# A change to a kernel

A Trainium2 kernel in raw Bass. Each change is traced through the code before it is run; then its result is given, and at the end why.

## The inputs

From the reference program:

~~~python
kernel_name = 'mk_decoder_postln_d1_seqx_r2_1c31dc'
~~~

The reference program's inputs, by name, type and shape:

~~~text
x: float32 [8, 512, 512]
ctx_1024: float32 [8, 512, 512]
L0_attn_qn_w: float32 [512]
L0_attn_qn_b: float32 [512]
L0_attn_q_w: float32 [512, 512]
L0_attn_q_b: float32 [512]
L0_attn_kvn_w: float32 [512]
L0_attn_kvn_b: float32 [512]
L0_attn_kv_w: float32 [512, 1024]
L0_attn_kv_b: float32 [1024]
L0_attn_out_w: float32 [512, 512]
L0_attn_out_b: float32 [512]
L0_attn_ln_w: float32 [32]
L0_attn_ln_b: float32 [32]
L0_attn_rh_w: float32 [512, 1]
L0_attn_rh_b: float32 [1]
L0_xattn_Wq: float32 [512, 512]
L0_xattn_Wk: float32 [512, 512]
L0_xattn_Wv: float32 [512, 512]
L0_ffn_cn_w1: float32 [512, 512]
L0_ffn_cn_b1: float32 [512]
L0_ffn_cn_w2: float32 [512, 256]
L0_ffn_cn_b2: float32 [256]
L0_ffn_cn_w3: float32 [256, 128]
L0_ffn_cn_b3: float32 [128]
L0_ffn_cn_w4: float32 [128, 1]
L0_ffn_cn_b4: float32 [1]
L0_ffn_gc_w1: float32 [512, 256]
L0_ffn_gc_b1: float32 [256]
L0_ffn_gc_w2: float32 [256, 128]
L0_ffn_gc_b2: float32 [128]
L0_ffn_gc_w3: float32 [128, 1]
L0_ffn_gc_b3: float32 [1]
L0_ffn_adaptive_range: float32 [1]
~~~

## The kernel

This version passes the check below. Parts that the changes do not touch are left out, as marked.

~~~python
from contextlib import ExitStack
import numpy as np
import concourse.bass as bass
from concourse import mybir
F32 = mybir.dt.float32
F32R = mybir.dt.float32r
ACT = mybir.ActivationFunctionType
ALU = mybir.AluOpType
AX_X = mybir.AxisListType.X
P = 128
B, S, D = 8, 512, 512
T = S // P
K = D // P
H, HD = 16, 32
# ... lines 15 to 17 left out
EPS = 1e-5
# ... lines 19 to 21 left out
PROJECT_DONE = (4, 8, 9, 10, 12, 14, 15, 16, 16, 16, 16, 16, 16, 16, 16, 16)
# ... lines 23 to 33 left out
ROW = 3 * HD
# ... lines 35 to 45 left out
    def next(self):
        self.n += 1
        return self.base + self.n
# ... lines 49 to 59 left out
        def sem(name):
            return ctx.enter_context(nc.semaphore("r_" + name))
# ... lines 62 to 65 left out
            self.xn = sb("xn", [P, 2, T, D])
# ... lines 67 to 78 left out
        self.x_in, self.c_in = [sem("x_in0"), sem("x_in1")], sem("c_in")
# ... lines 80 to 86 left out
        at = slice(half * K // 2, (half + 1) * K // 2)
# ... lines 88 to 90 left out
def attention_phase(nc, x, x1, w, ctx_in, w_next, ret):
    ctx = ExitStack()
    with ctx:
        def sb(name, shape, dt=F32):
            return ctx.enter_context(nc.sbuf_tensor("a_" + name, shape, dt))
        def sem(name):
            return ctx.enter_context(nc.semaphore("a_" + name))
# ... lines 98 to 121 left out
        minus_half = sb("minus_half", [P, T * HG])
# ... lines 123 to 138 left out
        with nc.sbuf_tensor("a_raw_q", [P, K, G, GQ], F32) as raw_q:
# ... lines 140 to 156 left out
        x_in, xvar_done, xrstd_done = sem("x_in"), sem("xvar_done"), sem("xrstd_done")
# ... lines 158 to 160 left out
        turned, mean_done, centred, squared = sem("turned"), sem("mean_done"), sem("centred"), sem("squared")
# ... lines 162 to 170 left out
        dve_step, pool_step = sem("dve_step"), sem("pool_step")
# ... lines 172 to 185 left out
        def run(unit):
# ... lines 187 to 190 left out
        def _(sp):
            def regroup(U, par):
# ... lines 193 to 195 left out
                for h in range(HG):
                    src = slice(h * HD, (h + 1) * HD)
# ... lines 198 to 200 left out
            def regroup_side(U, par, s):
                c = SIDES[s]
                sp.wait_ge(nTlo_done, 2 * U + s + 1)
                for h in range(HG):
                    src = slice(h * HD, (h + 1) * HD)
# ... lines 206 to 247 left out
        def _(pool):
# ... lines 249 to 259 left out
            def rotate(U, s):
# ... lines 261 to 279 left out
                nc.gpsimd.tensor_tensor(nv[:, :, :, HD // 2:HD], a0, a1, ALU.add).then_inc(turned, 1)
            def wide(a):
                return a.unsqueeze(2).broadcast_to((P, T * HG, HD))
            def centre(U, s):
                c = SIDES[s]
                pool.wait_ge(mean_done, 2 * U + s + 1)
                nc.gpsimd.tensor_tensor(n[:, c], n[:, c], wide(mean[:, c]), ALU.subtract).then_inc(centred, 1)
            def head_norm(U, s):
                c = SIDES[s]
                pool.wait_ge(var_done, 2 * U + s + 1)
                nc.gpsimd.tensor_tensor(rstd[:, c], rstd[:, c], minus_half[:, :], ALU.pow).then_inc(pool_step, 1)
# ... lines 291 to 300 left out
            def add_bias(b, t):
                pool.wait_ge(y_in, 16 * (b + 1))
                nc.gpsimd.tensor_tensor(y[:, t, :], y[:, t, :], out_bias[:, :], ALU.add).then_inc(y_biased, 1)
# ... lines 304 to 340 left out
            nc.gpsimd.tensor_tensor(ret.rstd[:, :], ret.rstd[:, :], minus_half[:, 0:T], ALU.pow).then_inc(ret.xrstd_done, 1)
        @block.vector
        def _(dve):
# ... lines 344 to 351 left out
            def x_stats(b, t):
                if t == 0:
                    dve.wait_ge(x_in, 16 * (b + 1))
# ... lines 355 to 358 left out
            def x_moments(b):
# ... lines 360 to 365 left out
                nc.vector.tensor_scalar(rstd_x[:, :], moments[:, :, 1], 1.0, EPS, ALU.mult, ALU.add).then_inc(xvar_done, 1)
            def x_radius():
                nc.vector.tensor_scalar(per_step[:, :], per_step[:, :], rh_b[:, 0:1], 0.01, ALU.add, ALU.mult).then_inc(dve_step, 1)
# ... lines 369 to 375 left out
                nc.vector.tensor_scalar(eps_next[:, :], per_step[:, :], EPS, None, ALU.mult).then_inc(dve_step, 1)
# ... lines 377 to 384 left out
            def z_low(b, t):
                at = slice(t * P, (t + 1) * P)
                dve.wait_ge(zhi_done, T * b + t + 1)
                nc.vector.tensor_tensor(zT_lo[:, :, at], bank_exp[t % 2][:, :].rearrange("p (k n) -> p k n", k=K),
                                        zT_hi[:, :, at].bitcast(F32), ALU.subtract).then_inc(zlo_done, 1)
            def save_qkv(U, g, t, bank):
                dve.wait_ge(qkv_done, T * U + t + 1)
                if t == 0:
                    if counts(U):
                        dve.wait_ge(turned, 2 * U)
                nc.vector.tensor_tensor(qk[:, t].rearrange("p h i -> p (h i)"), bank[:, 0:2 * GQ],
                                        qkv_bias[:, g, 0:2 * GQ], ALU.add)
                nc.vector.tensor_tensor(v[:, g, t, :], bank[:, 2 * GQ:3 * GQ],
                                        qkv_bias[:, g, 2 * GQ:3 * GQ], ALU.add).then_inc(qkv_saved, 1)
            def head_mean(U, s):
                c = SIDES[s]
                dve.wait_ge(turned, 2 * U + s + 1)
                nc.vector.tensor_reduce(mean[:, c], n[:, c], AX_X, ALU.add).then_inc(dve_step, 1)
                dve.wait_ge(dve_step, steps.next())
                nc.vector.tensor_scalar(mean[:, c], mean[:, c], 1.0 / HD, None, ALU.mult).then_inc(mean_done, 1)
            def head_var(U, s, first_of_batch):
# ... lines 406 to 410 left out
                nc.vector.tensor_reduce(rstd[:, c], turn[:, c, :].rearrange("p (n i) -> p n i", i=HD), AX_X, ALU.add).then_inc(dve_step, 1)
                dve.wait_ge(dve_step, steps.next())
                var = rstd[:, c].rearrange("p (t h) -> p t h", t=T)
                nc.vector.scalar_tensor_tensor(var, var, 1.0 / HD, eps_now[:, :].unsqueeze(2).broadcast_to((P, T, HG)),
                                               ALU.mult, ALU.add).then_inc(var_done, 1)
            def turn_low(U, s, bank):
                c = SIDES[s]
                dve.wait_ge(nThi_done, 2 * U + s + 1)
                nc.vector.tensor_tensor(nT_lo[:, c, :], bank[:, :], nT_hi[:, c, :].bitcast(F32),
                                        ALU.subtract).then_inc(nTlo_done, 1)
# ... lines 421 to 446 left out
            def attn_low(W, g):
                dve.wait_ge(attn_high, W + 1)
                nc.vector.tensor_tensor(attnT_lo[:, g, :], bank_o[:, :], attnT_hi[:, g, :].bitcast(F32),
                                        ALU.subtract).then_inc(attnT_done, 1)
            def add_out(b, t, bank):
                dve.wait_ge(y_biased, T * b + t + 1)
                dve.wait_ge(out_done, T * b + t + 1)
                nc.vector.tensor_tensor(y[:, t, :], bank[:, :], y[:, t, :],
                                        ALU.add).then_inc(y_sum, 1)
            def next_lower(m, half):
                raw, hi, lo = ret.split_part(m, half)
                dve.wait_ge(ret.w_high, SPLITS.index((m, half)) + 1)
                nc.vector.tensor_tensor(lo, raw, hi.bitcast(F32), ALU.subtract).then_inc(ret.w_low, 1)
            def next_stats():
                dve.wait_ge(ret.x_in[0], 16)
# ... lines 462 to 469 left out
                nc.vector.tensor_scalar(ret.rstd[:, :], ret.moments[:, :, 1], 1.0, EPS, ALU.mult, ALU.add).then_inc(ret.xvar_done, 1)
            def next_norm():
                dve.wait_ge(ret.xrstd_done, 1)
                for t in range(T):
                    nc.vector.tensor_scalar(ret.xn[:, 0, t, :], ret.xn[:, 0, t, :], ret.moments[:, t, 0:1], ret.rstd[:, t:t + 1],
                                            ALU.subtract, ALU.mult).then_inc(ret.x_done, 1)
# ... lines 476 to 532 left out
            def rotate(U, s):
# ... lines 534 to 545 left out
                nc.vector.tensor_tensor(nv[:, :, :, 0:HD // 2], a0, a1, ALU.subtract).then_inc(dve_step, 1)
# ... lines 547 to 550 left out
                nc.vector.tensor_tensor(nv[:, :, :, HD // 2:HD], a0, a1, ALU.add).then_inc(turned, 1)
            dve.wait_ge(x_in, 16)
# ... lines 553 to 595 left out
            nc.vector.tensor_tensor(wo_lo[:, :, :], raw_out, wo_hi[:, :, :].bitcast(F32), ALU.subtract).then_inc(out_low, 1)
# ... lines 597 to 623 left out
        def _(act):
            def x_norm(b, t):
# ... lines 626 to 628 left out
                nc.scalar.activation(z[:, t, :], z[:, t, :], ACT.Identity, bias=shift_x[:, t:t + 1],
                                     scale=rstd_x[:, t:t + 1]).then_inc(z_done, 1)
            def z_high(b, t):
# ... lines 632 to 635 left out
                nc.scalar.activation(zT_hi[:, :, at], bank_exp[t % 2][:, :].rearrange("p (k n) -> p k n", k=K),
                                     ACT.Copy).then_inc(zhi_done, 1)
# ... lines 638 to 641 left out
            def turn_high(U, s, bank):
# ... lines 643 to 647 left out
                nc.scalar.activation(nT_hi[:, c, :], bank[:, :], ACT.Copy).then_inc(nThi_done, 1)
            def sum_exps(U, par, i):
# ... lines 650 to 653 left out
                nc.scalar.activation(bank_max[i % NB][:, :], bank_max[i % NB][:, :], ACT.Exp,
                                     bias=neg_max[:, t, ROW + h:ROW + h + 1],
                                     accum_out=sums[:, par, t, h:h + 1]).then_inc(summed, 1)
            def save_inverse(U):
# ... lines 658 to 660 left out
                nc.scalar.activation(inverse[:, :], bank_t[0][:, :], ACT.Copy).then_inc(inverse_saved, 1)
            def save_max(U, par):
                act.wait_ge(maxrow_done, U + 1)
                for h in range(2):
                    nc.scalar.activation(stack[ROW:ROW + HG, par, h, :], bank_max[1][ROW:ROW + HG, :],
                                         ACT.Copy).then_inc(maxrow_saved, 1)
# ... lines 667 to 672 left out
            def attn_hi(W, g):
# ... lines 674 to 676 left out
                nc.scalar.activation(attnT_hi[:, g, :], bank_o[:, :], ACT.Copy).then_inc(attn_high, 1)
            def next_higher(m, half):
                raw, hi, lo = ret.split_part(m, half)
                act.wait_ge(ret.load_w, 16 * 3)
                nc.scalar.activation(hi, raw, ACT.Copy).then_inc(ret.w_high, 1)
# ... lines 682 to 707 left out
            def w_higher(k, c, g0, g1):
                raw = raw_q[:, k, g0:g1] if c == 0 else raw_kv[:, k, c - 1, g0:g1]
                return nc.scalar.activation(w_hi[:, k, g0:g1, c * GQ:(c + 1) * GQ], raw, ACT.Copy,
                                            scale=norm_wb[:, min(c, 1), k:k + 1])
# ... lines 712 to 725 left out
            nc.scalar.activation(wo_hi[:, :, :], raw_out, ACT.Copy).then_inc(out_high, 1)
# ... lines 727 to 741 left out
        def _(pe):
# ... lines 743 to 815 left out
            def project_item(b, g, m):
                U = G * b + g
                t, k = divmod(m, K)
                one = 1 if g == 0 else 2
                if k == 0:
# ... lines 821 to 829 left out
                    else:
                        pe.wait_ge(qkv_saved, T * (U + 3) + t + 1 - one)
# ... lines 832 to 859 left out
            def unit(b, g, left, more):
                U = G * b + g
                for i in range(T * HG):
# ... lines 863 to 865 left out
                    items = list(within(PROJECT_DONE, i)) if left >= 3 else []
# ... lines 867 to 909 left out
            def bias_products(g0, g1):
                for c in range(3):
                    for k in range(K):
                        src = raw_q[:, k, g0:g1] if c == 0 else raw_kv[:, k, c - 1, g0:g1]
# ... lines 914 to 950 left out
            pe.wait_ge(attnT_done, G * B)
# ... lines 952 to 974 left out
class Coupling:
    def __init__(self, nc, ctx):
        def sem(name):
            return ctx.enter_context(nc.semaphore("f_" + name))
# ... lines 979 to 997 left out
        self.x_in, self.split_low, self.last_out = sem("x_in"), sem("split_low"), sem("last_out")
# ... lines 999 to 1007 left out
def retention_phase(nc, x1, ctx_in, x2, w, ret, w_next, cou):
    with ExitStack() as ctx:
        def sb(name, shape, dt=F32):
            return ctx.enter_context(nc.sbuf_tensor("r_" + name, shape, dt))
        def sem(name):
            return ctx.enter_context(nc.semaphore("r_" + name))
        sb("room", [P, (ROOM_W + ROOM_Z + ROOM_STACK) // 4])
        part, xn, cn, stats, moments, rstd = ret.part, ret.xn, ret.cn, ret.stats, ret.moments, ret.rstd
# ... lines 1016 to 1018 left out
        minus_half = sb("minus_half", [P, T])
# ... lines 1020 to 1025 left out
        ystats, ymoments = sb("ystats", [P, T, 6]), sb("ymoments", [P, 2, T, 2])
        yrstd, yshift = sb("yrstd", [P, 2, T]), sb("yshift", [P, 2, T])
# ... lines 1028 to 1034 left out
        x_in, c_in = ret.x_in, ret.c_in
# ... lines 1036 to 1041 left out
        y_done, y_sum, x2_out = sem("y_done"), sem("y_sum"), [sem("x2_out0"), sem("x2_out1")]
        ystats_done, ymoments_done, yvar_done = sem("ystats_done"), sem("ymoments_done"), sem("yvar_done")
        yrstd_done, yshift_done, y_normed = sem("yrstd_done"), sem("yshift_done"), sem("y_normed")
        dve_step, pool_step = sem("dve_step"), sem("pool_step")
# ... lines 1046 to 1048 left out
        def a_batch(do, b, par, nxt=True):
            ages = {"now": (b, par), "next": (b + 1, 1 - par) if nxt else None}
# ... lines 1051 to 1053 left out
        def run(do, tables=lambda: None):
# ... lines 1055 to 1064 left out
        def _(sp):
            def load_in(b, par, pairs):
                if counts(32 * pairs):
                    sp.wait_ge(x2_out[par], 32 * pairs)
                sp.dma_start(xn[:, par], rows(x1, b)).then_inc(x_in[par], 16)
# ... lines 1070 to 1072 left out
            def store(b, par):
                out = rows(x2, b)
                for half in range(2):
                    at = slice(2 * half, 2 * half + 2)
                    sp.wait_ge(y_normed, T * b + 2 * half + 2)
                    sp.dma_start(out[:, at], xn[:, par, at]).then_inc(cou.last_out if b == B - 1 else x2_out[par], 16)
            for dst, src in loads:
                sp.dma_start(dst, src).then_inc(load, 16)
# ... lines 1081 to 1083 left out
            sp.wait_ge(v_done, T * B)
            sp.dma_start(cou.raw1, w_next["cn_w1"].rearrange("(k p) n -> p k n", p=P)).then_inc(cou.load_first, 16)
            sp.dma_start(cou.xn[:, :, :], rows(x2, 0)).then_inc(cou.x_in, 16)
# ... lines 1087 to 1089 left out
            for dst, src in loads_w:
                sp.dma_start(dst, src).then_inc(cou.load, 16)
# ... lines 1092 to 1096 left out
            for dst, src in loads_small:
                sp.dma_start(dst, src).then_inc(cou.load_small, 16)
            store(B - 1, 1)
            sp.wait_ge(cou.load_small, 16 * len(loads_small))
            for par in range(2):
                sp.wait_ge(x2_out[par], 32 * (B // 2 - par))
        @block.gpsimd
        def _(pool):
# ... lines 1105 to 1109 left out
            nc.gpsimd.memset(minus_half[:, :], -0.5).then_inc(pool_step, 1)
            pool.wait_ge(pool_step, steps.next())
            def x_rstd(b, par, _):
                pool.wait_ge(xvar_done, b + 1)
                nc.gpsimd.tensor_tensor(rstd[:, :], rstd[:, :], minus_half[:, :], ALU.pow).then_inc(xrstd_done, 1)
            def rotate(b, par, j):
# ... lines 1116 to 1118 left out
                nc.gpsimd.tensor_tensor(a[:, 2], a[:, 2], a[:, 3], ALU.add).then_inc(turned_kq, 1)
            def out_rstd(b, par, half):
                at = slice(2 * half, 2 * half + 2)
                pool.wait_ge(yvar_done, 2 * b + half + 1)
                nc.gpsimd.tensor_tensor(yrstd[:, par, at], yrstd[:, par, at], minus_half[:, 0:2], ALU.pow).then_inc(yrstd_done, 1)
                pool.wait_ge(yrstd_done, 2 * b + half + 1)
                nc.gpsimd.tensor_tensor(yshift[:, par, at], yshift[:, par, at], yrstd[:, par, at], ALU.mult).then_inc(yshift_done, 1)
# ... lines 1126 to 1130 left out
        def _(dve):
            steps = Steps()
            def x_stats(b, par, _):
                dve.wait_ge(x_in[par], 8 * (b - par) + 16)
# ... lines 1135 to 1142 left out
                nc.vector.tensor_scalar(rstd[:, :], moments[:, :, 1], 1.0, EPS, ALU.mult, ALU.add).then_inc(xvar_done, 1)
            def normalise_x(b, par, half):
                dve.wait_ge(xrstd_done, b + 1)
                for t in (2 * half, 2 * half + 1):
                    nc.vector.tensor_scalar(xn[:, par, t, :], xn[:, par, t, :], moments[:, t, 0:1], rstd[:, t:t + 1],
                                            ALU.subtract, ALU.mult).then_inc(x_done, 1)
            def turned(b, par, arg):
# ... lines 1150 to 1152 left out
                nc.vector.tensor_tensor(inT_lo[:, m, :, at], bank_in[m][t][:, :].rearrange("p (k n) -> p k n", k=K),
                                        inT_hi[:, m, :, at].bitcast(F32), ALU.subtract).then_inc(t_lo, 1)
# ... lines 1155 to 1173 left out
            def v_low(b, par, t):
                dve.wait_ge(v_hi_done, T * b + t + 1)
                nc.vector.tensor_tensor(v_lo[:, t, :], bank_t[t % 2][:, :], v_hi[:, t, :].bitcast(F32),
                                        ALU.subtract).then_inc(v_lo_done, 1)
# ... lines 1178 to 1186 left out
            def scores_low(b, par, mt):
                n = S - mt * P
                dve.wait_ge(s_hi_done, T * b + mt + 1)
                nc.vector.tensor_tensor(s_lo[:, mt, S - n:S], part[:, mt % 2, 0, 0:n],
                                        s_hi[:, mt, S - n:S].bitcast(F32), ALU.subtract).then_inc(s_lo_done, 1)
            def add_out(b, par, t):
                dve.wait_ge(y_done, T * b + t + 1)
                nc.vector.tensor_tensor(xn[:, par, t, :], bank_s[t % 2][:, :], xn[:, par, t, :], ALU.add).then_inc(y_sum, 1)
                dve.wait_ge(y_sum, T * b + t + 1)
                nc.vector.bn_stats(ystats[:, t, :], xn[:, par, t, :]).then_inc(ystats_done, 1)
            def out_moments(b, par, half):
# ... lines 1198 to 1204 left out
                nc.vector.tensor_scalar(yrstd[:, par, at], ymoments[:, par, at, 1], 1.0, EPS, ALU.mult, ALU.add).then_inc(yvar_done, 1)
            def next_lower(b, par, i):
                raw, sign, hi, lo = cou.splits()[i]
                dve.wait_ge(cou.split_high, i + 1)
                nc.vector.scalar_tensor_tensor(lo, raw, sign, hi.bitcast(F32), ALU.mult, ALU.subtract).then_inc(cou.split_low, 1)
            do = {"x_stats": x_stats, "x_norm": normalise_x, "turned": turned, "rotate": multiply, "kq_out": kq_low,
                  "v_out": v_low, "mask": mask_scores, "s_out": scores_low, "add": add_out,
                  "moments": out_moments, "c_split": next_lower}
            run(do, lambda: dve.wait_ge(load, 16 * len(loads)))
        @block.scalar
        def _(act):
            def turned(b, par, arg):
# ... lines 1217 to 1224 left out
                nc.scalar.activation(inT_hi[:, m, :, at], bank_in[m][t][:, :].rearrange("p (k n) -> p k n", k=K),
                                     ACT.Copy).then_inc(t_hi, 1)
# ... lines 1227 to 1234 left out
            def v_high(b, par, t):
                act.wait_ge(v_done, T * b + t + 1)
                if counts(b):
                    act.wait_ge(y_done, T * b)
                nc.scalar.activation(v_hi[:, t, :], bank_t[t % 2][:, :], ACT.Copy).then_inc(v_hi_done, 1)
            def scores_high(b, par, mt):
                n = S - mt * P
                act.wait_ge(s_masked, T * b + mt + 1)
                nc.scalar.activation(s_hi[:, mt, S - n:S], part[:, mt % 2, 0, 0:n], ACT.Copy).then_inc(s_hi_done, 1)
            def normalise_out(b, par, half):
                act.wait_ge(yshift_done, 2 * b + half + 1)
                for t in (2 * half, 2 * half + 1):
                    nc.scalar.activation(xn[:, par, t, :], xn[:, par, t, :], ACT.Identity, bias=yshift[:, par, t:t + 1],
                                         scale=yrstd[:, par, t:t + 1]).then_inc(y_normed, 1)
            def next_higher(b, par, i):
                raw, sign, hi, lo = cou.splits()[i]
                act.wait_ge(cou.load_first, 16)
                nc.scalar.activation(hi, raw, ACT.Copy, scale=sign).then_inc(cou.split_high, 1)
# ... lines 1253 to 1255 left out
        def _(pe):
# ... lines 1257 to 1261 left out
            def turn(b, par, arg):
# ... lines 1263 to 1275 left out
                src = xn[:, par, t] if m == 0 else cn[:, t]
# ... lines 1277 to 1279 left out
            def project_pair(b, par, j):
                m, half = divmod(j, 2)
                src = 1 - m
# ... lines 1283 to 1315 left out
            def weigh(b, par, t):
                at = slice(t * P, (t + 1) * P)
# ... lines 1318 to 1327 left out
                last.then_inc(y_done, 1)
            pe.wait_ge(const_done, 1)
            pe.wait_ge(ret.w_low, len(SPLITS))
            run({"pair": project_pair, "v": project_v, "turn": turn, "scores": scores, "weigh": weigh})
CYCLES = 3
STAGES = [
    ("first", "new", 0), ("l3", "run", 0), ("scale", "old", 0), ("first_out", "new", 0), ("l3_out", "run", 0),
    ("factors", "old", 0), ("first_low", "new", 0), ("first", "new", (1, 0)), ("z", "run", 0), ("first", "new", (1, 1)),
    ("couple", "run", 0), ("first", "new", 2), ("first_out", "new", 1), ("first", "new", 3),
    ("mul", "run", (1, 0)), ("mul", "run", (1, 1)), ("mix", "run", (1, 0)), ("mix", "run", (1, 1)),
    ("mul", "run", (1, 2)), ("mix", "run", (1, 2)), ("mixed", "run", (1, 0)), ("l2", "run", (1, 0)),
    ("mul", "run", (1, 3)), ("mix", "run", (1, 3)), ("mixed", "run", (1, 1)), ("l2", "run", (1, 1)),
    ("mixed", "run", (1, 2)), ("l2", "run", (1, 2)), ("mixed", "run", (1, 3)), ("l2", "run", (1, 3)),
    ("y_scale", "old", 0), ("y_scale", "old", 1), ("first_low", "new", 1), ("y", "old", 0), ("y", "old", 1), ("first_out", "new", 2), ("second", "new", 0),
    ("l2_out", "run", 1), ("y_scale", "old", 2), ("y_scale", "old", 3), ("first_out", "new", 3), ("second_out", "new", 0), ("first_low", "new", 2),
    ("l3", "run", 1), ("twist", "run", 0), ("l3_out", "run", 1), ("second", "new", 1),
    ("twist", "run", 1), ("first_low", "new", 3), ("second_out", "new", 1), ("z", "run", 1), ("gate", "new", 0),
    ("couple", "run", 1),
    ("second", "new", 2), ("gate", "new", 1), ("second", "new", 3),
    ("mul", "run", (2, 0)), ("mul", "run", (2, 1)), ("mix", "run", (2, 0)), ("mix", "run", (2, 1)),
    ("mul", "run", (2, 2)), ("mix", "run", (2, 2)), ("mixed", "run", (2, 0)), ("l2", "run", (2, 0)),
    ("mul", "run", (2, 3)), ("mix", "run", (2, 3)), ("mixed", "run", (2, 1)),
    ("l2", "run", (2, 1)), ("second_out", "new", 2), ("mixed", "run", (2, 2)), ("l2", "run", (2, 2)),
    ("mixed", "run", (2, 3)), ("l2", "run", (2, 3)), ("sums", "run", 0), ("second_out", "new", 3),
    ("y", "old", 2),
# ... lines 1353 to 1361 stand in the diff
            return ctx.enter_context(nc.sbuf_tensor("f_" + name, shape, dt))
        def sem(name):
            return ctx.enter_context(nc.semaphore("f_" + name))
        xT_hi, xT_lo = sb("xT_hi", [P, 2, K, S], F32R), sb("xT_lo", [P, 2, K, S], F32R)
        tw = sb("tw", [P, 2, K, S])
        sb("room", [P, (ROOM_Z + ROOM_STACK) // 4])
        xf, xn, xw, gw1, gw2, gw3 = cou.xf, cou.xn, cou.xw, cou.gw1, cou.gw2, cou.gw3
        w1_hi, w1_lo, w2_hi, w2_lo = cou.w1_hi, cou.w1_lo, cou.w2_hi, cou.w2_lo
        w3_hi, w3_lo, w4_hi, w4_lo = cou.w3_hi, cou.w3_lo, cou.w4_hi, cou.w4_lo
        biases, derived = cou.biases, cou.derived
        ident = sb("ident", [P, P])
        minus_half = sb("minus_half", [P, T])
# ... lines 1374 to 1384 left out
        scale, turned_rows, crossed = sb("scale", [P, 3, T]), sb("turned_rows", [P, 3, T]), sb("crossed", [P, 2, T])
        y = sb("y", [P, T, D])
        ystats, ymoments = sb("ystats", [P, T, 6]), sb("ymoments", [P, T, 2])
        yrstd, yshift = sb("yrstd", [P, T]), sb("yshift", [P, T])
# ... lines 1389 to 1392 left out
        const_done, x_in, xf_in = sem("const_done"), cou.x_in, sem("xf_in")
        twisted = sem("twisted")
        t_done, t_hi, t_lo = sem("t_done"), sem("t_hi"), sem("t_lo")
        first_done, first_hi, first_lo, first_saved = sem("first_done"), sem("first_hi"), sem("first_lo"), sem("first_saved")
        second_done, second_saved = sem("second_done"), sem("second_saved")
        mixed_done, mix_hi, mix_lo = sem("mixed_done"), sem("mix_hi"), sem("mix_lo")
        l2_done, l2_hi, l2_lo = sem("l2_done"), sem("l2_hi"), sem("l2_lo")
        l3_done, l3_hi, l3_lo = sem("l3_done"), sem("l3_hi"), sem("l3_lo")
        z_done, tanh_done, coupled = sem("z_done"), sem("tanh_done"), sem("coupled")
# ... lines 1402 to 1412 stand in the diff
            for name, _, arg in STAGES:
                if name in ("transpose", "turned") and name in do:
                    do[name](0, 0, arg)
            if "split" in do:
                for i in range(K, 9):
# ... lines 1418 to 1424 stand in the diff
                sp.wait_ge(t_done, T * b)
                if b == B - 1:
                    sp.wait_ge(cou.last_out, 32)
                sp.dma_start(xn[:, :, :], rows(x2, b)).then_inc(x_in, 16)
            def load_xf(b):
                if counts(b):
                    sp.wait_ge(yvar_done, b)
                else:
                    sp.wait_ge(cou.split_low, 9)
                sp.dma_start(xf[:, :, :], rows(x2, b)).then_inc(xf_in, 16)
            def store_y(b):
                sp.wait_ge(y_done, T * b + T)
# ... lines 1437 to 1450 stand in the diff
            nc.gpsimd.memset(ident[:, :], 0.0).then_inc(pool_step, 1)
            pool.wait_ge(pool_step, steps.next())
            nc.gpsimd.affine_select(out=ident[:, :], in_=ident[:, :], compare_op=ALU.not_equal, fill=1.0,
                                    base=0, pattern=[[-1, P]], channel_multiplier=1).then_inc(const_done, 1)
# ... lines 1455 to 1460 stand in the diff
        @block.vector
        def _(dve):
            steps = Steps()
            def lower(lo, a, hi):
                return nc.vector.tensor_tensor(lo, a, hi.bitcast(F32), ALU.subtract)
            def moments_of(stats, moments, var, done):
                step = steps.next()
                dve.wait_ge(dve_step, step)
                for t in range(T):
                    last = nc.vector.bn_aggr(moments[:, t, :], stats[:, t, :])
                last.then_inc(dve_step, 1)
                dve.wait_ge(dve_step, steps.next())
                nc.vector.tensor_scalar(var[:, :], moments[:, :, 1], 1.0, EPS, ALU.mult, ALU.add).then_inc(done, 1)
            def turned(b, par, t):
                at = slice(t * P, (t + 1) * P)
# ... lines 1476 to 1481 left out
                nc.vector.tensor_reduce(sums[:, t, :], bank, AX_X, ALU.add)
                lower(xT_lo[:, par, :, at], bank, xT_hi[:, par, :, at]).then_inc(t_lo, 1)
                if t == T - 1:
# ... lines 1485 to 1487 left out
                    nc.vector.tensor_reduce(mean[:, :], sums[:, :, :].rearrange("p t k -> p k t"), AX_X, ALU.add).then_inc(dve_step, 1)
# ... lines 1489 to 1493 left out
            def split(i):
                raw, sign, hi, lo = cou.splits()[i]
                dve.wait_ge(cou.split_high, i + 1)
                nc.vector.scalar_tensor_tensor(lo, raw, sign, hi.bitcast(F32), ALU.mult, ALU.subtract).then_inc(cou.split_low, 1)
            def gate(b, par, step):
                if step == 2:
                    dve.wait_ge(g_act, 3 * b + 3)
                    nc.vector.tensor_scalar(base[:, par:par + 1], gtanh[:, :], derived[:, 3:4], 0.1, ALU.mult, ALU.add).then_inc(base_done, 1)
            multiplied = {}
            def mul(b, par, arg):
# ... lines 1504 to 1515 left out
            def mix(b, par, arg):
# ... lines 1517 to 1524 left out
                nc.vector.tensor_tensor(mixed[:, j, :], at, term[:, j % 2, :], ALU.add).then_inc(mixed_done, 1)
            def twist(b, par, half):
# ... lines 1527 to 1533 left out
                for j in (2 * half, 2 * half + 1):
                    dve.wait_ge(dve_step, multiplied[j])
                    nc.vector.tensor_tensor(tw[:, par, j, :], tw[:, par, j, :], term[:, j % 2, :], ALU.subtract).then_inc(twisted, 1)
# ... lines 1537 to 1547 left out
            def couple(b, par, c):
                dve.wait_ge(tanh_done, CYCLES * b + c + 1)
                if c == 0:
                    dve.wait_ge(base_done, b + 1)
                    nc.vector.tensor_scalar(beta[:, :], coupling[:, :], derived[:, 2:3], base[:, par:par + 1],
                                            ALU.mult, ALU.add).then_inc(coupled, 1)
                    return
                nc.vector.tensor_scalar(coupling[:, :], coupling[:, :], derived[:, 2:3], base[:, par:par + 1], ALU.mult, ALU.add).then_inc(dve_step, 1)
                dve.wait_ge(dve_step, steps.next())
            def add_couplings(b, par, _):
# ... lines 1558 to 1561 left out
                nc.vector.tensor_scalar(alpha[:, :], product, -1.0, 1.0, ALU.mult, ALU.add)
                nc.vector.tensor_tensor(beta[:, :], beta[:, :], coupling[:, :], ALU.add).then_inc(coupled, 1)
# ... lines 1564 to 1567 left out
            def final_factors(b, par, _):
                dve.wait_ge(scale_done, b + 1)
                third, first, second = (turned_rows[:, i, :] for i in range(3))
                nc.vector.tensor_scalar(third, third, derived[:, 2:3], base[:, par:par + 1], ALU.mult, ALU.add).then_inc(dve_step, 1)
                dve.wait_ge(dve_step, steps.next())
                if counts(b):
                    dve.wait_ge(y_scaled, T * b)
                nc.vector.tensor_tensor(crossed[:, 0, :], third, second, ALU.mult)
                nc.vector.tensor_tensor(crossed[:, 1, :], third, first, ALU.mult).then_inc(dve_step, 1)
                dve.wait_ge(dve_step, steps.next())
                nc.vector.scalar_tensor_tensor(scale[:, 0, :], crossed[:, 0, :], -1.0, first, ALU.mult, ALU.add).then_inc(dve_step, 1)
                nc.vector.tensor_tensor(scale[:, 1, :], second, crossed[:, 1, :], ALU.add)
                nc.vector.scalar_tensor_tensor(scale[:, 2, :], second, -1.0, crossed[:, 1, :], ALU.mult, ALU.subtract)
# ... lines 1581 to 1587 stand in the diff
                    last = nc.vector.scalar_tensor_tensor(y[:, t, at], xf[:, t, src * P:(src + 1) * P],
                                                          scale[:, sign, t:t + 1], y[:, t, at], ALU.mult, ALU.add)
                last.then_inc(dve_step, 1)
                dve.wait_ge(dve_step, steps.next())
                last = nc.vector.bn_stats(ystats[:, t, :], y[:, t, :])
                if t == T - 1:
# ... lines 1594 to 1599 stand in the diff
                     "mul": mul, "mix": mix, "mixed": mixed_out, "twist": twist, "l2_out": l2_out, "l3_out": l3_out,
                     "couple": couple, "sums": add_couplings, "scale": take_scale, "factors": final_factors, "y": add_twist,
                     "y_shift": shift_y})
        @block.scalar
        def _(act):
            def turned(b, par, t):
                at = slice(t * P, (t + 1) * P)
                act.wait_ge(t_done, T * b + t + 1)
                if counts(K * (b - 1)):
                    act.wait_ge(second_done, K * (b - 1))
                nc.scalar.activation(xT_hi[:, par, :, at], bank_w[t % 3][:, :].rearrange("p (k n) -> p k n", k=K),
                                     ACT.Copy).then_inc(t_hi, 1)
            def split(i):
                raw, sign, hi, lo = cou.splits()[i]
                act.wait_ge(cou.load, 16 * 3)
                nc.scalar.activation(hi, raw, ACT.Copy, scale=sign).then_inc(cou.split_high, 1)
            def gelu(full, hi, bank, bias):
                nc.scalar.activation(full, bank, ACT.Gelu, bias=biases[:, bias:bias + 1])
                return nc.scalar.activation(hi, bank, ACT.Gelu, bias=biases[:, bias:bias + 1])
            def first_out(b, par, j):
# ... lines 1620 to 1630 left out
                nc.scalar.activation(xw[:, par, j, :], bank[:, :], ACT.Copy).then_inc(first_saved, 1)
            def second_out(b, par, j):
# ... lines 1633 to 1635 left out
                nc.scalar.activation(tw[:, par, j, :], bank_w[(T + K + j) % 3][:, :], ACT.Copy).then_inc(second_saved, 1)
            def gate(b, par, step):
                act.wait_ge(g_done, 3 * b + step + 1)
                if step == 0:
                    for m in range(2):
                        last = nc.scalar.activation(gh[:, m:m + 1], bank_g[:, m:m + 1], ACT.Gelu, bias=biases[:, 7 + m:8 + m])
                elif step == 1:
                    last = nc.scalar.activation(gh[:, 2:3], bank_g[:, 2:3], ACT.Gelu, bias=biases[:, 9:10])
                else:
                    if counts(b):
                        act.wait_ge(base_done, b)
                    last = nc.scalar.activation(gtanh[:, :], bank_g[:, 3:4], ACT.Tanh, bias=derived[:, 1:2], scale=0.5)
                last.then_inc(g_act, 1)
            def mix(b, par, arg):
                c, j = arg
# ... lines 1651 to 1674 left out
            def tanh(b, par, c):
                act.wait_ge(z_done, CYCLES * b + c + 1)
                if c > 0:
                    act.wait_ge(coupled, 2 * b + c)
                elif counts(b):
                    act.wait_ge(scale_t, b)
                nc.scalar.activation(coupling[:, :], bank_z[:, :], ACT.Tanh, bias=derived[:, 0:1], scale=0.5).then_inc(tanh_done, 1)
            def couple(b, par, c):
# ... lines 1683 to 1688 stand in the diff
                    if counts(b):
# ... lines 1690 to 1697 stand in the diff
                     "y_scale": scale_y, "y_norm": y_norm})
        @block.tensor
        def _(pe):
            mm = nc.tensor.matmul
            TWIST = (K + 1, 3, 0, K)
            def three(bank, a_hi, a_lo, b_hi, b_lo, first, last):
                mm(bank, a_hi, b_hi, start=first, stop=False)
                mm(bank, a_lo, b_hi, start=False, stop=False)
                return mm(bank, a_hi, b_lo, start=False, stop=last)
            def transpose(b, par, t):
                pe.wait_ge(x_in, 16 * (b + 1))
# ... lines 1709 to 1712 left out
                for k in range(K):
                    last = nc.tensor.transpose(bank_w[t % 3][:, k * P:(k + 1) * P], xn[:, t, k * P:(k + 1) * P], ident[:, :])
                last.then_inc(t_done, 1)
            def first(b, par, arg):
                j, half = arg if isinstance(arg, tuple) else (arg, None)
# ... lines 1718 to 1722 left out
                at = slice(j * P, (j + 1) * P)
# ... lines 1724 to 1727 left out
            def second(b, par, j):
# ... lines 1729 to 1734 left out
                at = slice(j * P, (j + 1) * P)
# ... lines 1736 to 1809 left out
def xpos_tables():
# ... lines 1811 to 1813 left out
    scale = np.power(base[None, :].astype(np.float64), (pos / f(512.0))[:, None].astype(np.float64)).astype(f)
# ... lines 1815 to 1849 left out
~~~

## The check

Each version is built for the chip and then run in the instruction-level simulator with its race detector on. The run must end, and the outputs must be finite and agree with the reference within bounds. A version can fail by a data race, a semaphore race, a deadlock, NaN or inf, wrong values, a read of memory that it has not written, or a refusal by the build. The simulator fills memory that was never written with NaN and refuses most reads of bytes that still belong to an earlier tile.

## Change 1, to the kernel above

~~~diff
--- before.py
+++ after.py
@@ -1353,9 +1353,15 @@
     ("transpose", "next", 0), ("transpose", "next", 1), ("transpose", "next", 2), ("l2_out", "run", 2), ("y", "old", 3),
     ("l3", "run", 2), ("y_moments", "old", 0), ("l3_out", "run", 2), ("turned", "next", 0), ("turned", "next", 1),
     ("y_shift", "old", 0), ("l2", "new", (0, 0)), ("l2", "new", (0, 1)), ("z", "run", 2), ("transpose", "next", 3),
-    ("turned", "next", 2), ("y_norm", "old", 0), ("y_norm", "old", 1), ("turned", "next", 3), ("tanh", "run", 2),
+    ("turned", "next", 2), ("turned", "next", 3), ("y_norm", "old", 0), ("y_norm", "old", 1), ("tanh", "run", 2),
     ("l2", "new", (0, 2)), ("l2", "new", (0, 3)), ("l2_out", "new", 0), ("gate", "new", 2),
     ("y_norm", "old", 2), ("y_norm", "old", 3)]
+def drain_stages():
+    stages = list(STAGES)
+    for c in (1, 2):
+        mul, mix = stages.index(("mul", "run", (c, 1))), stages.index(("mix", "run", (c, 0)))
+        stages[mul], stages[mix] = stages[mix], stages[mul]
+    return stages
 def coupling_phase(nc, x2, out, cou):
     with ExitStack() as ctx:
         def sb(name, shape, dt=F32):
@@ -1402,11 +1408,11 @@
         mean_done, g_done, g_act, base_done = sem("mean_done"), sem("g_done"), sem("g_act"), sem("base_done")
         scale_t, scale_done, y_scaled, yvar_done = sem("scale_t"), sem("scale_done"), sem("y_scaled"), sem("yvar_done")
         yrstd_done, yshift_done, y_done, y_out = sem("yrstd_done"), sem("yshift_done"), sem("y_done"), sem("y_out")
-        scale_ready = sem("scale_ready")
+        scale_ready, last_half = sem("scale_ready"), sem("last_half")
         dve_step, pool_step = sem("dve_step"), sem("pool_step")
         block = ctx.enter_context(nc.Block())
-        def a_pass(do, **ages):
-            for name, age, arg in STAGES:
+        def a_pass(do, stages, **ages):
+            for name, age, arg in stages:
                 if ages.get(age) is not None and name in do:
                     do[name](*ages[age], arg)
         def run_all(do):
@@ -1418,7 +1424,7 @@
                     do["split"](i)
             for b in range(B + 2):
                 at = {"new": b, "next": b + 1, "run": b - 1, "old": b - 2}
-                a_pass(do, **{age: (n, n % 2) for age, n in at.items() if 0 <= n < B})
+                a_pass(do, drain_stages() if b == B else STAGES, **{age: (n, n % 2) for age, n in at.items() if 0 <= n < B})
         @block.sync
         def _(sp):
             def load_x(b):
@@ -1437,14 +1443,18 @@
                 sp.dma_start(rows(out, b), y[:, :, :]).then_inc(y_out, 16)
             load_x(1)
             for b in range(B + 2):
-                if b >= 2:
+                if 2 <= b <= B:
                     load_xf(b - 2)
                 if b >= 3:
                     store_y(b - 3)
                 if b + 2 < B:
                     load_x(b + 2)
-            store_y(B - 1)
-            sp.wait_ge(y_out, 16 * B)
+            for t in range(T):
+                sp.wait_ge(y_done, T * (B - 1) + t + 1)
+                if t == T - 1:
+                    sp.wait_ge(last_half, 1)
+                sp.dma_start(out[B - 1, t * P:(t + 1) * P, :], y[:, t, :]).then_inc(y_out, 16)
+            sp.wait_ge(y_out, 16 * (B - 1) + 16 * T)
         @block.gpsimd
         def _(pool):
             steps = Steps()
@@ -1455,6 +1465,14 @@
             nc.gpsimd.memset(minus_half[:, :], -0.5).then_inc(pool_step, 1)
             pool.wait_ge(pool_step, steps.next())
             def y_moments(b, par, _):
+                if b == B - 1:
+                    for t in range(T):
+                        one = slice(t, t + 1)
+                        pool.wait_ge(yvar_done, b + t + 1)
+                        nc.gpsimd.tensor_tensor(yrstd[:, one], yrstd[:, one], minus_half[:, one], ALU.pow).then_inc(yrstd_done, 1)
+                        pool.wait_ge(yrstd_done, b + t + 1)
+                        nc.gpsimd.tensor_tensor(yshift[:, one], yshift[:, one], yrstd[:, one], ALU.mult).then_inc(yshift_done, 1)
+                    return
                 pool.wait_ge(yvar_done, b + 1)
                 nc.gpsimd.tensor_tensor(yrstd[:, :], yrstd[:, :], minus_half[:, :], ALU.pow).then_inc(yrstd_done, 1)
             run_all({"y_moments": y_moments})
@@ -1581,7 +1599,24 @@
                 dve.wait_ge(dve_step, steps.next())
                 nc.vector.tensor_scalar(scale[:, 0, :], scale[:, 0, :], 1.0, None, ALU.add).then_inc(scale_ready, 1)
                 dve.wait_ge(scale_ready, b + 1)
+            def last_rows(b, t):
+                one = slice(t, t + 1)
+                dve.wait_ge(y_scaled, T * b + t + 1)
+                nc.vector.scalar_tensor_tensor(y[:, t, :], xn[:, t, :], scale[:, 0, one], y[:, t, :], ALU.mult,
+                                               ALU.add).then_inc(dve_step, 1)
+                dve.wait_ge(dve_step, steps.next())
+                nc.vector.bn_stats(ystats[:, t, :], y[:, t, :]).then_inc(dve_step, 1)
+                dve.wait_ge(dve_step, steps.next())
+                nc.vector.bn_aggr(ymoments[:, t, :], ystats[:, t, :]).then_inc(dve_step, 1)
+                dve.wait_ge(dve_step, steps.next())
+                if t == 0:
+                    dve.wait_ge(y_done, T * b)
+                nc.vector.tensor_scalar(yshift[:, one], ymoments[:, t, 0:1], -1.0, None, ALU.mult)
+                nc.vector.tensor_scalar(yrstd[:, one], ymoments[:, t, 1:2], 1.0, EPS, ALU.mult, ALU.add).then_inc(yvar_done, 1)
             def add_twist(b, par, t):
+                if b == B - 1:
+                    last_rows(b, t)
+                    return
                 dve.wait_ge(y_scaled, T * b + t + 1)
                 for q, (src, sign) in enumerate(((2, 1), (3, 2), (0, 2), (1, 1))):
                     at = slice(q * P, (q + 1) * P)
@@ -1594,6 +1629,12 @@
                     last.then_inc(dve_step, 1)
                     moments_of(ystats, ymoments, yrstd, yvar_done)
             def shift_y(b, par, _):
+                if b == B - 1:
+                    half = slice(D // 2, D)
+                    dve.wait_ge(yshift_done, b + T)
+                    nc.vector.tensor_scalar(y[:, T - 1, half], y[:, T - 1, half], ymoments[:, T - 1, 0:1], yrstd[:, T - 1:T],
+                                            ALU.subtract, ALU.mult).then_inc(last_half, 1)
+                    return
                 dve.wait_ge(yrstd_done, b + 1)
                 nc.vector.scalar_tensor_tensor(yshift[:, :], ymoments[:, :, 0], -1.0, yrstd[:, :], ALU.mult, ALU.mult).then_inc(yshift_done, 1)
             run_all({"split": split, "turned": turned, "first_low": first_low, "gate": gate,
@@ -1683,6 +1724,16 @@
                 if c < 2:
                     tanh(b, par, c)
             def scale_y(b, par, t):
+                if b == B - 1:
+                    if t == 0:
+                        act.wait_ge(scale_ready, b + 1)
+                        act.wait_ge(x_in, 16 * B)
+                        act.wait_ge(y_out, 16 * b)
+                    for q, (src, sign) in enumerate(((2, 1), (3, 2), (0, 2), (1, 1))):
+                        last = nc.scalar.activation(y[:, t, q * P:(q + 1) * P], xn[:, t, src * P:(src + 1) * P], ACT.Copy,
+                                                    scale=scale[:, sign, t:t + 1])
+                    last.then_inc(y_scaled, 1)
+                    return
                 if t == 0:
                     act.wait_ge(scale_ready, b + 1)
                     act.wait_ge(xf_in, 16 * (b + 1))
@@ -1690,8 +1741,9 @@
                         act.wait_ge(y_out, 16 * b)
                 nc.scalar.activation(y[:, t, :], xf[:, t, :], ACT.Copy, scale=scale[:, 0, t:t + 1]).then_inc(y_scaled, 1)
             def y_norm(b, par, t):
-                act.wait_ge(yshift_done, b + 1)
-                nc.scalar.activation(y[:, t, :], y[:, t, :], ACT.Identity, bias=yshift[:, t:t + 1],
+                act.wait_ge(yshift_done, b + 1 + (t if b == B - 1 else 0))
+                at = slice(0, D // 2 if b == B - 1 and t == T - 1 else D)
+                nc.scalar.activation(y[:, t, at], y[:, t, at], ACT.Identity, bias=yshift[:, t:t + 1],
                                      scale=yrstd[:, t:t + 1]).then_inc(y_done, 1)
             run_all({"split": split, "turned": turned, "first_out": first_out, "second_out": second_out,
                      "gate": gate, "mix": mix, "l2_out": l2_out, "l3_out": l3_out, "couple": couple, "tanh": tanh,
~~~

### Trace

1. Hunks in order.
   - `STAGES`: `("turned","next",3)` moves ahead of `y_norm` 0 and 1.
   - `drain_stages` swaps `mul (c,1)` with `mix (c,0)` for c = 1, 2, used in pass 8.
   - New semaphore `last_half`; `a_pass` takes a stage list.
   - sync: `load_xf` only for 2 <= b <= 8; the last batch is stored as four DMAs; the final `y_out` wait changes.
   - gpsimd: batch 7 handles `yrstd`, `yshift` per column.
   - vector: `last_rows` replaces the twist for batch 7; `shift_y` normalises half of row tile 3.
   - scalar: batch 7 builds the crossed quarters in `y` from `xn`; `y_norm` waits per t and halves t = 3.

2. Stage move. Vector and gpsimd tables have no `y_norm`, so only the scalar queue changes: `turned` 3 now precedes `y_norm` 0 and 1. Could the transpose it waits for need a `y_norm` of the same pass? In pass b the transpose is of batch b+1, loaded in sync iteration b-1. Before that load sync waits for `load_xf(b-3)` (`yvar_done` of batch b-4, pass b-2) and `store_y(b-4)` (`y_done` from pass b-2). Both lie in earlier passes. No cycle forms here; part of `transpose`'s waits is left out, but its position on the tensor queue is unchanged.

3. Swap. In both places the list reads `mul (c,0), mul (c,1), mix (c,0)`, so the two swapped entries are adjacent and both `index` calls find one. The result is `mul 0, mix 0, mul 1, mix 1`. The scalar table, as printed, holds `mix` but no `mul`, so its order stays. On the vector engine each `mix` still follows its own `mul`. `multiplied[j]` is filled before being read, since `mul 0` comes first. Step counts: `mul 0` takes n+1, then `mix 0` can wait for n+1, then `mul 1` takes the next. `mul (c,2)` still follows `mix (c,0)`, so `term[:, 0]` is not reused early. The bodies are mostly left out and support nothing further.

4. Inputs for batch 7. Is `xn` really rows of batch 7? Loads are `cou.xn` with batch 0, `load_x(1)`, then `load_x(b+2)` for b+2 = 2..7: eight, `x_in` = 128. `act.wait_ge(x_in, 16 * B)` asks 128. Nothing loads `xn` after that. `transpose` only reads it. It has the same `rows(x2, b)` layout as `xf`. `load_xf` now covers 0..6, and the batch-7 paths read no `xf`, nor wait for `xf_in` 128.

5. `scale_y`, batch 7, t = 0: waits `scale_ready` 8, `x_in` 128, `y_out` 112. Sync iteration 9 does `store_y(6)`, the seventh store, giving 112; it needs `y_done` 28, supplied in pass 8. So the old `y` is stored before being overwritten. The scalar engine now reads `scale[:, 1]` and `scale[:, 2]`, which formerly only the vector engine read. Their writes precede the `tensor_scalar` that increments `scale_ready`, on a queue the Trainium skill describes as strict FIFO, with each VectorE op's pipeline emptied before the next; the increment therefore comes after both writes. Nothing overwrites `scale` after batch 7.

6. Values. Quarter q gets `xn[src] * scale[sign]` with the same pairs as before, then `last_rows` adds `xn * scale0`. That is the old sum in another order. Each t increments `y_scaled` once, 29..32, on the last of four activations in one queue; `last_rows` waits `T*b+t+1`, the same values.

7. `last_rows` steps: three `dve_step` increments, three `steps.next()`. The chain sum, `bn_stats`, `bn_aggr` is waited at every link. `ymoments` of batch 6 was last read by `shift_y(6)`, which fed `yshift_done` 7, then `y_norm` and `y_scaled` 29, so the overwrite is ordered. Before `yshift` and `yrstd` are written, t = 0 waits `y_done` 28: all batch-6 `y_norm` reads are over. The columns for t = 1..3 follow. The `yshift` write has no increment, but the `yrstd` write behind it increments `yvar_done`, again the same queue.

8. Counts. `yvar_done`: seven from batches 0..6, then 8, 9, 10, 11; gpsimd waits b+t+1 = 8..11. `yrstd_done`: 7 then 8..11, each waited before the multiply, which closes the Q7 read-after-write warning. `yshift_done`: seven by vector, then 8..11 by gpsimd. Could the two producers race on one wait? Gpsimd's eighth follows `yvar_done` 8, which follows `y_done` 28, which follows the scalar wait for `yshift_done` 7. Ordered. `y_norm` waits 8+t; t = 3 asks 11. `shift_y` waits b+T = 11.

9. Formula: `yshift` = -mean, times rstd; identity gives (y - mean) * rstd. The vector half uses subtract then mult on `yrstd` already raised to -0.5. The halves 0:256 and 256:512 of `y[:, 3]` do not overlap, and `yshift_done` 11 follows the `yrstd` write.

10. Queues in pass 9 (only old = 7 lives). Vector: factors, y 0..3, shift. Scalar: y_scale 0..3, then y_norm. Gpsimd: moments once, looping over t. `scale_y` waits for no vector work beyond `scale_ready`, so no circle appears.

11. Stores. Tile t waits `y_done` 29+t; t = 3 also `last_half` 1. Total `y_out`: 112 + 64 = 176 = 16*7 + 16*4, and only the full total is awaited over the four DMAs in flight. `out[B-1, t*P:(t+1)*P, :]` presumes a [B, S, D] output and (t p) row order; `rows` is left out, while the column slices `t*P` of the transposed tile agree with that order. `sp.wait_ge(xf)`-type waits needed after batch 6: none.

12. Legality: gpsimd operands are SBUF [P, 1] slices of equal shape; pointer scalars are fp32 [P, 1]; activations with a pointer `scale` and Copy already stood. One extra semaphore; no new buffer.

13. Weighing: no fault found. The riskiest new access is the direct reuse of `xn` and of `y`, `yrstd` and `yshift` for batch 7, closed by `act.wait_ge(x_in, 16 * B)`, `act.wait_ge(y_out, 16 * b)` and `dve.wait_ge(y_done, T * b)`. The remaining doubt lies in the omitted `mul`/`mix` bodies and in `rows`. The forecast is that this version passes.

Verdict before the run: it passes the check (chance of passing: 87 in 100).

### Result

The version passed the check. It also gave the right result on a Trainium2 chip.

## Why change 1 passed

A near version failed with a semaphore race:

~~~text
SemaphoreRace: DVE (I-20220) increments semaphore 237:f_y_done from 31 to 32 and is not ordered after SP (I-18608)'s wait for it >= 29, which can be met by Activation (I-21438) (incremented it to 29) and also by this update: on hardware the wait may pass after either.
~~~

From that version to this one:

~~~diff
--- before.py
+++ after.py
@@ -1409,5 +1409,5 @@
         scale_t, scale_done, y_scaled, yvar_done = sem("scale_t"), sem("scale_done"), sem("y_scaled"), sem("yvar_done")
         yrstd_done, yshift_done, y_done, y_out = sem("yrstd_done"), sem("yshift_done"), sem("y_done"), sem("y_out")
-        scale_ready = sem("scale_ready")
+        scale_ready, last_half = sem("scale_ready"), sem("last_half")
         dve_step, pool_step = sem("dve_step"), sem("pool_step")
         block = ctx.enter_context(nc.Block())
@@ -1451,5 +1451,7 @@
                     load_x(b + 2)
             for t in range(T):
-                sp.wait_ge(y_done, T * (B - 1) + t + 1 + (t == T - 1))
+                sp.wait_ge(y_done, T * (B - 1) + t + 1)
+                if t == T - 1:
+                    sp.wait_ge(last_half, 1)
                 sp.dma_start(out[B - 1, t * P:(t + 1) * P, :], y[:, t, :]).then_inc(y_out, 16)
             sp.wait_ge(y_out, 16 * (B - 1) + 16 * T)
@@ -1632,5 +1634,5 @@
                     dve.wait_ge(yshift_done, b + T)
                     nc.vector.tensor_scalar(y[:, T - 1, half], y[:, T - 1, half], ymoments[:, T - 1, 0:1], yrstd[:, T - 1:T],
-                                            ALU.subtract, ALU.mult).then_inc(y_done, 1)
+                                            ALU.subtract, ALU.mult).then_inc(last_half, 1)
                     return
                 dve.wait_ge(yrstd_done, b + 1)
~~~

The likeliest break was the completion count of the last batch, because row tile 3 is normalised by two engines. Here every `y_done` increment comes from the scalar engine's `y_norm`: 28 through batch 6, then 29 to 32. The vector half increments `last_half`, and before storing tile 3 the sync queue waits for both `sp.wait_ge(y_done, T * (B - 1) + t + 1)`, which is 32, and `sp.wait_ge(last_half, 1)`.

The near version let the vector half increment `y_done` too and asked 33 for the last tile. That instruction waited only for `dve.wait_ge(yshift_done, b + T)`, value 11, which orders it after the gpsimd multiplies and not after any `y_norm` of the batch or any sync wait for a `y_done` value above 28. The message says this: the DVE update (31 to 32 in that run) "is not ordered after" SP's wait for 29, which either it or Activation's increment can meet. If DVE's arrived first, 29 would be reached with `y[:, 0, :]` not yet normalised and its store would start; that outcome was not run.

The deciding rule comes from the message: a wait must not be one that unordered increments of different engines can each meet. The new semaphore satisfies it. The version passed the check and was right on the chip.

The trace in hindsight. The forecast was right. Step 11 names the `last_half` wait, but no step says why that half may not count on `y_done`; step 8 asks the two-producer question only of `yshift_done`, where its answer (7, then 8 to 11) holds. Step 5 leans on "each VectorE op's pipeline emptied before the next" as well as on the queue; the Trainium skill says that drain is not a data-visibility fence, so that clause adds nothing; the strict FIFO queue, on which step 7's "again the same queue" for the `yshift` write also rests, carries both steps. Step 10's "Vector: factors, y 0..3, shift" omits `take_scale`, which runs first under `("scale", "old", 0)`. Step 3's `term` and step-count claims rest on left-out bodies, step 11's row order on the left-out `rows`; the pass settles both, and step 5's doubt for the checker. The counts 128, 112, 28, 11 and 176 recompute correctly.

To carry over. When a change splits the last piece of work between two engines, check whether both increment the semaphore that earlier, smaller waits also use; unless the second engine's increment is ordered after those waits or after the increments they counted, it needs its own semaphore and its own wait.
